# A change to a kernel

A Trainium2 kernel in raw Bass. Each change is traced through the code before it is run; then its result is given, and at the end why.

## The inputs

The reference program's inputs, by name, type and shape:

~~~text
x: float32 [64, 256, 256]
ctx_768: float32 [64, 77, 192]
L0_xattn_Wq: float32 [256, 512]
L0_xattn_Wk: float32 [192, 512]
L0_xattn_Wv: float32 [192, 512]
L0_xattn_Wo: float32 [512, 256]
L0_xattn_bo: float32 [256]
L0_ffn_sim_matrix: float32 [256, 16]
L0_ffn_gates: float32 [16]
L0_ffn_q_proj: float32 [16, 256, 64]
L0_ffn_k_proj: float32 [16, 256, 64]
L0_ffn_v_proj: float32 [16, 256, 64]
L0_ffn_o_proj: float32 [16, 64, 256]
~~~

## The kernel

This version passes the check below. Parts that the changes do not touch are left out, as marked.

~~~python
import concourse.bass as bass
from concourse import mybir
from concourse.alu_op_type import AluOpType as ALU
from contextlib import ExitStack
F32 = mybir.dt.float32
F32R = mybir.dt.float32r
U32 = mybir.dt.uint32
ACT = mybir.ActivationFunctionType
AX = mybir.AxisListType
def xattn_moe_kernel(nc, x, ctx_in, Wq, Wk, Wv, Wo, bo, sim_matrix, gates, q_proj, k_proj, v_proj, o_proj, out, rw_dram):
    B, T, C = x.shape
    NC, DC = ctx_in.shape[1:]
    P = 128
    NT = T // P
    CC = C // P
    INNER = Wq.shape[1]
    D = 64
    H = INNER // D
    HC = INNER // P
    GB = 3
# ... lines 21 to 25 left out
    PC = (HN + P - 1) // P
    REST = HN - (PC - 1) * P
    E = sim_matrix.shape[1]
    QKV = 3 * D
    EP = E // 2
    assert DC == P + D
    EPS = 1e-5
    TINY = 1e-12
    SCALE = D ** -0.5
    MASKED = -1e30
    BIG = 3e38
    A_ORDER = ("E0", "S0", "S1", "S2", "S3", "E1", "E2", "PT0", "PT1", "PT2", "E3", "M1", "XT", "M2", "M3", "Y", "L1", "L2")
# ... lines 38 to 44 left out
    SLOT = {job: slot for jobs in JOBS for slot, job in jobs.items()}
    OPENING = (("ct", 0), ("k", 0), ("k", 1), ("g", 0), ("g", 1), ("xT", 0), ("k", 2), ("g", 2), ("g", 3), ("k", 3), ("g", 4),
# ... lines 47 to 51 left out
    B_FILLS, B_BANKS = B_QKV + NT * EP, 3
    C_QK, C_S, C_PT, C_PV = 0, 1, 2, 3
    assert B_FILLS % B_BANKS == 0
    HB = H // 2
# ... lines 56 to 64 left out
    def at(per_batch, n, which):
        return per_batch * n + which + 1
    def on(n):
        return 0 <= n < B
    def job(i, slot):
        if slot not in JOBS[i % 3] or i < -1:
            return None
        kind, f = JOBS[i % 3][slot]
# ... lines 73 to 83 left out
        for at_step in range(-1, i + 1):
# ... lines 85 to 105 left out
    FIRST_Dblock = 6
# ... lines 107 to 110 left out
    with es:
        def sb(name, shape, dt=F32):
            return es.enter_context(nc.sbuf_tensor(name, shape, dt))
        def split(name, shape):
            return sb(name + "_hi", shape, F32R), sb(name + "_lo", shape, F32R)
        def sem(name):
            return es.enter_context(nc.semaphore(name))
        wq = sb("wq", [P, H, C], F32R)
# ... lines 119 to 122 left out
        wo2 = split("wo2", [P, EP, C])
        wsim = [t[:, :, 0:E] for t in wqkv]
        bo_all = sb("bo_all", [P, C])
        sig = sb("sig", [P, E])
        ident = sb("ident", [P, P])
        causal = sb("causal", [P, T])
        expo = sb("expo", [P, 2 * NT])
        iota = sb("iota", [P, E])
# ... lines 131 to 148 stand in the diff
        both = sb("both", [P, 2, 2, KP], F32R)
        only = sb("only", [P, 2, 2, KP], F32R)
        draft = sb("draft", [P, 2, 4 * C], F32R)
        gq = sb("gq", [P, HC, CC, 2, 2 * NC], F32R)
        uo = sb("uo", [P, PC, 2, C], F32R)
        s_max = sb("s_max", [P, 2 * NT, HB])
        pT_hi = sb("pT_hi", [P, PC * T], F32R)
        pT_lo = sb("pT_lo", [P, PC * T], F32R)
        pT = [w_[:, :].rearrange("p (a b) -> p a b", a=PC) for w_ in (pT_hi, pT_lo)]
        p_sum = sb("p_sum", [P, 2, 2, NT, HB])
# ... lines 159 to 183 left out
        x2n = mix[:, 2:2 + NT, :]
# ... lines 185 to 194 left out
        banks_b = [es.enter_context(nc.psum_tensor(f"bank_b{k}", [P, 512], F32)) for k in range(B_BANKS)]
        banks_c = [es.enter_context(nc.psum_tensor(f"bank_c{k}", [P, 512], F32)) for k in range(2)]
        def bank_a(slot):
            return banks_a[A_ORDER.index(slot) % A_BANKS]
        def first_bank(kind, f):
            return banks_a[OPENING.index((kind, f)) % A_BANKS]
        def bank_job(gm, kind, f):
# ... lines 202 to 209 stand in the diff
            return bank_a(f"PT{k}") if n else first_bank("pT", k)
        def bank_b(fill):
            return banks_b[fill % B_BANKS]
        def bank_y(n):
            return bank_a("Y") if n else banks_c[0]
        def bank_c(fill):
            return banks_c[{C_QK: 1, C_S: 0, C_PT: 1, C_PV: 0}[fill]]
        bank_rT = banks_c[0]
        def bank_y2(n, t):
            if n == B - 1:
                return (banks_c[1], banks_a[1])[t][:, 0:C]
            return (banks_a[0] if n == B - 2 else banks_c[1])[:, t * C:(t + 1) * C]
# ... lines 222 to 227 stand in the diff
        ct_fill, ct_hi, ct_evac = sem("ct_fill"), sem("ct_hi"), sem("ct_evac")
        kv_fill, kv_hi, kv_evac = sem("kv_fill"), sem("kv_hi"), sem("kv_evac")
        g_fill, g_hi, g_evac = sem("g_fill"), sem("g_hi"), sem("g_evac")
        u_fill, u_hi, u_evac = sem("u_fill"), sem("u_hi"), sem("u_evac")
        g_in, u_in = sem("g_in"), sem("u_in")
        draft_out = [sem(f"draft_out{k}") for k in range(FIRST_Dblock)]
        first_out = [sem(f"first_out{k}") for k in range(FIRST_Dblock)]
        wq_fill, wq_hi = sem("wq_fill"), sem("wq_hi")
        b_fill, b_hi, b_evac = sem("b_fill"), sem("b_hi"), sem("b_evac")
        rT_fill, y2_fill, y2_evac = sem("rT_fill"), sem("y2_fill"), sem("y2_evac")
        c_fill, c_hi, c_evac = sem("c_fill"), sem("c_hi"), sem("c_evac")
        x_in, ct_in, y_out = sem("x_in"), sem("ct_in"), sem("y_out")
# ... lines 240 to 246 stand in the diff
        top_ready, idx_ready = sem("top_ready"), sem("idx_ready")
        pool_step = sem("pool_step")
        g_ready, e_ready, w_ready, w_sum_ready = sem("g_ready"), sem("e_ready"), sem("w_ready"), sem("w_sum_ready")
        rw_ready, qkv_ready, v2_ready = sem("rw_ready"), sem("qkv_ready"), sem("v2_ready")
        rwT_ready, rwT_out, rw_all_in, aT2_ready = sem("rwT_ready"), sem("rwT_out"), sem("rw_all_in"), sem("aT2_ready")
# ... lines 252 to 269 stand in the diff
            eng.sem_inc(passed, 1)
        SP_COLS = EP * T // 2
# ... lines 272 to 274 left out
        E4 = E // 4
# ... lines 276 to 283 left out
        def output_piece(k):
            heads = slice(k * HB, (k + 1) * HB)
            hi = wo[:, heads, :].rearrange("p a b -> p (a b)")
# ... lines 287 to 291 left out
        def chunked_piece(dst, src, n):
            cols = n * src.shape[2]
            hi, lo = [t.rearrange("p a b -> p (a b)") for t in dst]
            return ([(lambda s: s[:, 0:cols].rearrange("p (a b) -> p a b", a=n), src)], [(hi, lambda s: s[:, 0:cols])],
                    [(lo, hi, lambda s: s[:, 0:cols])])
        def context_piece(dst, src):
            hi, lo = dst
# ... lines 299 to 303 left out
        wq_rows = rw_all[:, 0:EP // 2, :].rearrange("p a b -> p (a b)").rearrange("p (a i) -> p a i", a=CC)
# ... lines 305 to 316 left out
        STAGE = (0, 1, 2, 0, 1, 2, 0, 1, 2, 3, 4, 1, 3, 4, 1, 3)
# ... lines 318 to 322 left out
        @block.sync
        def _(sp):
# ... lines 325 to 332 stand in the diff
                rows = ctx_in[GB * gm:min(GB * gm + GB, B), :, :].rearrange("b k d -> (b k) d")
                for k in range(2):
                    keys = slice(k * TK, min((k + 1) * TK, rows.shape[0]))
                    count = keys.stop - keys.start
                    if count > 0:
                        sp.dma_start(ct[0:count, k, 0:DC], rows[keys, :]).then_inc(ct_in, 16)
                        sp.dma_start(ct[0:count, k, DC:2 * P], rows[keys, P:DC]).then_inc(ct_in, 16)
            def store_g(gm, f):
                sp.wait_ge(g_evac, at(H, gm, f))
# ... lines 342 to 346 left out
            def store_u(gm, f):
                hc, slot, at_k = f // 2, (H + f) % FIRST_Dblock, draft_of(gm, "u", f)
# ... lines 349 to 386 left out
            def store(n):
                if n < B - 1:
                    sp.wait_ge(y2_evac, at(1, n, 0))
                    sp.dma_start(out[n, :, :].rearrange("(t p) c -> p t c", p=P), y_tile(n)[:, :, :]).then_inc(y_out, 16)
                    return
                for t in range(NT):
                    sp.wait_ge(y2_evac, at(1, n, t))
                    sp.dma_start(out[n, t * P:(t + 1) * P, :], y[:, t, :]).then_inc(y_out, 16)
            load_ctx(0)
            def load_weights(pieces):
                for k in pieces:
                    held = [p for p in range(k) if STAGE[p] == STAGE[k]]
                    if held:
                        sp.wait_ge(wt_ready, held[-1] + 1)
                    elif STAGE[k] >= 3:
                        sp.wait_ge(wq_twice, 2 * CC)
                    for view, src in PIECES[k][0]:
# ... lines 404 to 416 stand in the diff
                    if kind == "g":
                        store_g(gm, f)
                    elif kind == "u":
                        store_u(gm, f)
            def step(i):
                if i % 3 == 2 and i // 3 + 3 < GROUPS:
                    load_ctx(i // 3 + 3)
                if i % 3 == 2 and on(i + 1):
                    load_u(i + 1)
                if on(i + 2):
                    load_g(i + 2)
                turn(i, "E1")
# ... lines 429 to 434 stand in the diff
                    load_u(i + 2)
                if on(i + 3):
# ... lines 437 to 461 left out
            turn(-1, "M1")
            turn(-1, "L1")
# ... lines 464 to 469 stand in the diff
            turn(0, "M1")
            load_weights((15,))
# ... lines 472 to 477 left out
            sp.wait_ge(y_out, 16 * (B - 1 + NT))
        @block.tensor
        def _(pe):
# ... lines 481 to 486 left out
            def freed(slot, i):
                for back in range(A_BANKS, 3 * len(A_ORDER), A_BANKS):
                    place = A_ORDER.index(slot) - back
                    held, at_step = A_ORDER[place % len(A_ORDER)], i + place // len(A_ORDER)
                    if held[:2] == "PT":
                        if on(at_step + 1) and at_step >= 0:
                            return pe.wait_ge(pt_evac, at(3, at_step + 1, int(held[2])))
# ... lines 494 to 512 stand in the diff
                else:
                    taken(f if kind == "ct" else 0, kind, f)
# ... lines 515 to 531 left out
                    else:
                        pe.wait_ge(b_evac, b_read(n - 1, fill - B_BANKS + B_FILLS))
# ... lines 534 to 546 stand in the diff
                pe.wait_ge(ct_in, 64 * full + 32 * (gm + 1 - full))
                for tile, count in tiles:
                    for k in range(2):
                        last = nc.tensor.transpose(bank_job(gm, "ct", 0)[:, k * KP + tile * TK:k * KP + tile * TK + count],
                                                   ct[0:count, tile, k * P:(k + 1) * P], ident[0:count, 0:count])
# ... lines 552 to 567 left out
            def j_g(gm, f):
                hc, cc = f // 2, f % 2
# ... lines 570 to 587 left out
            def a_s(n, j):
                half, t = j // 2, j % 2
# ... lines 590 to 600 left out
            def a_pT(n, k):
                if k == 0:
                    pe.wait_ge(p_ready, at(2, n, 1))
                for t, chunk in ([(0, c) for c in range(PC - 1)], [(t, PC - 1) for t in range(NT)], [(1, c) for c in range(PC - 1)])[k]:
                    rows, col = (REST, t) if chunk == PC - 1 else (P, chunk)
# ... lines 606 to 608 left out
            def a_y(n, t):
# ... lines 610 to 618 left out
                for chunk in range(PC):
                    rows = slice(0, REST if chunk == PC - 1 else P)
# ... lines 621 to 625 left out
            def query_weights():
                pe.wait_ge(wq_twice, 2 * CC)
                for k in range(HB):
                    for e in range(2):
                        for cc in range(CC):
                            last = nc.tensor.transpose((banks_b[1:3] + banks_c)[k][:, e * C + cc * P:e * C + (cc + 1) * P],
                                                       stage[1 + cc][:, (2 * k + e) * P:(2 * k + e + 1) * P], ident[:, :])
# ... lines 633 to 639 stand in the diff
                last.then_inc(b_fill, 1)
            def b_qkv(n, j):
                fill, ep, t = B_QKV + j, j // NT, j % NT
                ring_b(n, fill)
                weights(n, W_QKV + ep)
                if ep == 0:
                    if n == 0:
                        pe.wait_ge(sim_step, 5)
                    pe.wait_ge(b_evac, b_read(n, B_XT + t))
                lo = 0 if ep == 0 else E + 2 * ep * QKV
                cols = slice(lo, E + 2 * (ep + 1) * QKV)
                for cc in range(CC):
                    last = product(bank_b(fill)[:, 0:cols.stop - lo], part(x2T, slice(None), cc, slice(t * P, (t + 1) * P)),
                                   part(wqkv, slice(None), cc, cols), cc == 0, cc == CC - 1)
                last.then_inc(b_fill, 1)
# ... lines 655 to 690 left out
            def c_y(n, quarter):
                t, half = quarter // 2, quarter % 2
# ... lines 693 to 714 left out
            for k, (kind, f) in enumerate(OPENING):
# ... lines 716 to 724 left out
                    j_v(0, f)
                elif kind == "g":
# ... lines 727 to 739 stand in the diff
                    gm, kind, f = job(i, slot)
                    freed(slot, i)
# ... lines 742 to 751 left out
            def step(i):
                nxt, ahead, now, before, earlier = i + 2, i + 1, i, i - 1, i - 2
                def do(n, fn, *k):
                    if on(n):
                        fn(n, *k)
                def fill(slot, n, fn, *k):
                    if on(n):
                        freed(slot, i)
                        fn(n, *k)
# ... lines 761 to 788 left out
                turn(i, "E3")
                do(before, b_qkv, 15)
# ... lines 791 to 797 stand in the diff
                    c_y(B - 2, 0)
                    c_y(B - 2, 1)
# ... lines 800 to 834 left out
            for k in range(3):
                freed(f"PT{k}", 0)
                a_pT(1, k)
# ... lines 838 to 845 stand in the diff
            freed("Y", 0)
            a_y(1, 0)
# ... lines 848 to 853 left out
        def _(act):
            copy = ACT.Copy
            def split_weights(k):
                act.wait_ge(wt_in[STAGE[k]], 16 * loads_before(k))
                for hi, view in PIECES[k][1]:
                    last = nc.scalar.activation(hi, view(stage[STAGE[k]]), copy)
                last.then_inc(wt_hi, 1)
# ... lines 861 to 871 stand in the diff
                    act.wait_ge(pad_done, 2)
                src = bank_job(gm, "ct", 0)[:, 0:2 * KP].rearrange("p (a b) -> p a b", a=2)
                act.wait_ge(ct_fill, at(1, gm, 0))
                nc.scalar.activation(cT[0][:, 0, keys], src[:, 0, keys], copy)
                nc.scalar.activation(cT[0][0:D, 1, keys], src[0:D, 1, keys], copy)
                nc.scalar.activation(cT[1][D:P, 1, keys], src[D:P, 1, keys], copy).then_inc(ct_hi, 1)
            def stacks(src, k, cols):
# ... lines 879 to 881 left out
                nc.scalar.activation(both[0:D, k, 1, cols], src[D:P, cols], copy).then_inc(kv_hi, 1)
# ... lines 883 to 898 left out
            def draft_free(gm, kind, f):
                i, slot = step_of(gm, kind, f), SLOT[kind, f]
# ... lines 901 to 920 left out
            def first_g(f):
                slot = f % FIRST_Dblock
# ... lines 923 to 927 left out
                nc.scalar.activation(dst[:, 0, :, 1:GB], src[:, :, NC:KEYS].rearrange("p h (b k) -> p h b k", b=GB - 1), copy).then_inc(g_hi, 1)
            def j_u(gm, f):
# ... lines 930 to 932 left out
                else:
                    slot = (H + f) % FIRST_Dblock
                    act.wait_ge(first_out[slot], first_stored(H + f)[slot])
                    if f >= FIRST_Dblock and f % 2 == 0:
                        act.wait_ge(uo_rows[(f - FIRST_Dblock) // 2], 16 * len(first_rows(f - FIRST_Dblock)))
                    dst = first_dblock[slot][0:TK, :]
                dst = dst.rearrange("p (h l c) -> p l h c", h=2, l=2)
                nc.scalar.activation(dst[:, 0], bank_job(gm, "u", f)[0:TK, :].rearrange("p (h c) -> p h c", h=2), copy).then_inc(u_hi, 1)
            def a_exp(n, j):
                half, t = j // 2, j % 2
                act.wait_ge(s_max_ready, at(2 * NT, n, j))
# ... lines 944 to 950 stand in the diff
                if k == 1:
                    nc.scalar.activation(pT[0][0:REST, PC - 1, :], bank_pt(n, 1)[0:REST, 0:T], copy).then_inc(pt_hi, 1)
                else:
                    t = k // 2
                    nc.scalar.activation(pT[0][:, 0:PC - 1, t * P:(t + 1) * P],
                                         bank_pt(n, k)[:, :].rearrange("p (a b) -> p a b", a=PC - 1), copy).then_inc(pt_hi, 1)
            def b_xT(n, t):
                act.wait_ge(b_fill, b_at(n, B_XT + t))
                nc.scalar.activation(x2T[0][:, :, t * P:(t + 1) * P], bank_b(B_XT + t)[:, 0:CC * P].rearrange("p (a b) -> p a b", a=CC),
                                     copy).then_inc(b_hi, 1)
# ... lines 961 to 963 left out
            def b_first(n, t):
# ... lines 965 to 969 left out
                    act.wait_ge(qkv_ready, at(NT, n - 1, t))
                for e in range(2):
# ... lines 972 to 987 stand in the diff
                else:
# ... lines 989 to 995 stand in the diff
            def c_qk(n):
                src = bank_c(C_QK)[:, 0:T]
# ... lines 998 to 1000 left out
                nc.scalar.activation(q_rows[0:D, :], src[0:D, :], copy)
                nc.scalar.activation(k_hi[n][D:P, :], src[D:P, :], copy)
                nc.scalar.activation(q_stack[n][D:P, :], src[0:D, :], copy)
                nc.scalar.activation(k_stack[n][0:D, :], src[D:P, :], copy).then_inc(c_hi, 1)
            def c_exp(n):
                for t in range(NT):
                    keys = slice(t * P, t * P + (t + 1) * P)
                    act.wait_ge(c_evac, c_read(n, C_S) - NT + 1 + t)
                    nc.scalar.activation(p2[:, keys], p2[:, keys], ACT.Exp, bias=m2[:, t:t + 1], scale=-1.0,
                                         accum_out=p2_sum[:, 0, t:t + 1]).then_inc(p2_exp, 1)
# ... lines 1011 to 1022 left out
            def c_rw(n):
# ... lines 1024 to 1028 left out
                for k in range(2):
                    nc.scalar.dma_start(rw_all[k * D:(k + 1) * D, :, :],
                                        rw_dram[:, :].rearrange("(a k) t -> k a t", k=2)[k].partition_broadcast(D)).then_inc(rw_all_in, 16)
            def c_pv(n):
                act.wait_ge(c_fill, c_at(n, C_PV))
                nc.scalar.activation(aT2[:, :], bank_c(C_PV)[:, 0:T], copy).then_inc(aT2_ready, 1)
            def c_mix(n, j):
# ... lines 1036 to 1038 left out
                nc.scalar.activation(mixs[0][:, 2 * j:2 * j + 2, :], mix[:, 2 * j:2 * j + 2, :], copy).then_inc(mix_hi, 1)
            for kind, f in OPENING:
                if kind == "ct":
                    j_ct(f)
                    if f == 0:
                        split_weights(W_K)
                elif kind == "k":
# ... lines 1046 to 1052 stand in the diff
                    j_g(0, f)
                elif kind == "u":
                    j_u(0, f)
                elif kind == "xT":
                    a_xT(f)
                elif kind == "s":
# ... lines 1059 to 1066 stand in the diff
                    act.wait_ge(small_in, 48)
                    nc.scalar.activation(half_e[:, :], sig[:, :], ACT.Exp, scale=-1.0).then_inc(sig_step, 1)
            def turn(i, slot):
                if job(i, slot):
                    gm, kind, f = job(i, slot)
# ... lines 1072 to 1081 left out
            def step(i):
                nxt, ahead, now, before, earlier = i + 2, i + 1, i, i - 1, i - 2
                def do(n, fn, *k):
                    if on(n):
                        fn(n, *k)
# ... lines 1087 to 1093 left out
                turn(i, "E1")
                turn(i, "E2")
                do(ahead, a_pT, 0)
# ... lines 1097 to 1112 stand in the diff
                do(now, b_first, 1)
                turn(i, "L1")
                do(before, c_pv)
# ... lines 1116 to 1136 left out
            split_weights(9)
            turn(0, "E1")
            split_weights(10)
# ... lines 1140 to 1146 stand in the diff
            split_weights(12)
            a_xT(2)
# ... lines 1149 to 1157 left out
        def _(dve):
# ... lines 1159 to 1166 left out
            V.memset(q_rows.bitcast(F32)[D:P, :], 0.0).then_inc(pad_done, 1)
            def split_weights(k):
                dve.wait_ge(wt_hi, k + 1 if k < CC else k + 1 - CC)
                for lo, hi, view in PIECES[k][2]:
                    last = V.tensor_tensor(lo, view(stage[STAGE[k]]), hi.bitcast(F32), ALU.subtract)
# ... lines 1172 to 1182 stand in the diff
                    V.bn_stats(stats[k][:, t, :], src[:, t, :]).then_inc(ln_stats[k], 1)
                for t in range(NT):
                    dve.wait_ge(ln_stats[k], at(2 * NT, n, t))
                    apart(dve)
# ... lines 1187 to 1197 stand in the diff
                dve.wait_ge(x_in, 16 * (n + 1))
                ln_a(0, n, xt)
            def ln2_a(n):
                dve.wait_ge(y_evac, at(1, n, 0))
                ln_a(1, n, x2_tiles[n % 3])
            def b_norm(n, k):
                if k == 0:
                    dve.wait_ge(ln_pow[1], at(1, n, 0))
                    V.tensor_tensor(rn[:, 0, :], pow_out[1][:, 0, :], pow_out[1][:, 1, :], ALU.mult).then_inc(rn_step, 1)
# ... lines 1207 to 1209 left out
                else:
                    dve.wait_ge(rn_step, at(3, n, 1))
# ... lines 1212 to 1221 stand in the diff
                dve.wait_ge(ct_hi, at(1, gm, 0))
                for rows, k in ((slice(0, P), 0), (slice(0, D), 1)):
                    last = V.tensor_tensor(cT[1][rows, k, keys], src[rows, k, keys], cT[0].bitcast(F32)[rows, k, keys],
                                           ALU.subtract)
                last.then_inc(ct_evac, 1)
            def stacks(src, k, cols):
                for e, rows in enumerate((slice(0, D), slice(D, P))):
# ... lines 1229 to 1236 left out
            def first_g(f):
                src = bank_job(0, "g", f)[:, 0:2 * KP].rearrange("p (h x) -> p h x", h=2)
                hi, lo = [gq[:, f // 2, f % 2, k, :].rearrange("p (h k) -> p h k", h=2) for k in range(2)]
                V.tensor_tensor(lo, src[:, :, 0:NC], hi.bitcast(F32), ALU.subtract)
                dst = first_dblock[f % FIRST_Dblock][:, 0:GB * 4 * NC].rearrange("p (b l h k) -> p l h b k", b=GB, l=2, h=2)
                V.tensor_tensor(dst[:, 1, :, 1:GB], src[:, :, NC:KEYS].rearrange("p h (b k) -> p h b k", b=GB - 1),
                                dst[:, 0, :, 1:GB].bitcast(F32), ALU.subtract).then_inc(g_evac, 1)
            def j_g(gm, f):
# ... lines 1245 to 1250 left out
                V.tensor_tensor(dst[:, 1], src.rearrange("p h (b k) -> p h b k", b=GB), dst[:, 0].bitcast(F32),
                                ALU.subtract).then_inc(g_evac, 1)
            def j_u(gm, f):
                dve.wait_ge(u_hi, at(H, gm, f))
                dst = (dblock[draft_of(gm, "u", f)] if gm else first_dblock[(H + f) % FIRST_Dblock])[0:TK, :].rearrange("p (h l c) -> p l h c", h=2, l=2)
                V.tensor_tensor(dst[:, 1], bank_job(gm, "u", f)[0:TK, :].rearrange("p (h c) -> p h c", h=2), dst[:, 0].bitcast(F32),
                                ALU.subtract).then_inc(u_evac, 1)
# ... lines 1258 to 1264 stand in the diff
                    dve.wait_ge(p_ready, at(2, n - 1, half))
                V.reciprocal(p_sum[:, half, 1, :, :], p_sum[:, half, 0, :, :]).then_inc(p_sum_ready, 1)
            def a_pT(n, k):
                dve.wait_ge(pt_hi, at(3, n, k))
                if k == 1:
                    V.tensor_tensor(pT[1][0:REST, PC - 1, :], bank_pt(n, 1)[0:REST, 0:T], pT[0][0:REST, PC - 1, :].bitcast(F32),
                                    ALU.subtract).then_inc(pt_evac, 1)
                else:
                    cols = slice(k // 2 * P, (k // 2 + 1) * P)
                    V.tensor_tensor(pT[1][:, 0:PC - 1, cols], bank_pt(n, k)[:, :].rearrange("p (a b) -> p a b", a=PC - 1),
                                    pT[0][:, 0:PC - 1, cols].bitcast(F32), ALU.subtract).then_inc(pt_evac, 1)
            def a_y(n):
                dve.wait_ge(y_fill, at(1, n, 0))
                dve.wait_ge(xb_ready, at(1, n, 0))
                V.tensor_tensor(x2_tiles[n % 3][:, :, :].rearrange("p a b -> p (a b)"), bank_y(n)[:, :],
                                xb[:, :, :].rearrange("p a b -> p (a b)"), ALU.add).then_inc(y_evac, 1)
# ... lines 1281 to 1307 left out
            def b_qkv(n, j):
                fill, ep, t = B_QKV + j, j // NT, j % NT
                dve.wait_ge(b_fill, b_at(n, fill))
                for k in range(2):
                    e = 2 * ep + k
                    src = bank_b(fill)[:, k * QKV:(k + 1) * QKV]
                    if ep == 1:
                        dve.wait_ge(acc_opened, at(NT, n, t))
                    else:
                        dve.wait_ge(b_evac, b_read(n, fill - NT) - 1 + k)
                    V.scalar_tensor_tensor(acc[:, t, k, :], src, rw[:, t, e:e + 1], acc[:, t, k, :],
                                           ALU.mult, ALU.add).then_inc(b_evac, 1)
# ... lines 1320 to 1327 left out
            def c_s(n):
                dve.wait_ge(c_fill, c_at(n, C_S))
                apart(dve)
                for t in range(NT):
                    keys = slice(t * P, t * P + (t + 1) * P)
                    V.tensor_tensor_reduce(out=p2[:, keys], in0=bank_c(C_S)[:, keys], in1=causal[:, T - (t + 1) * P:T],
                                           scale=-SCALE, scalar=BIG, op0=ALU.add, op1=ALU.min,
                                           accum_out=m2[:, t:t + 1]).then_inc(c_evac, 1)
# ... lines 1336 to 1377 left out
            def step(i):
                nxt, ahead, now, before, earlier = i + 2, i + 1, i, i - 1, i - 2
                def do(n, fn, *k):
                    if on(n):
                        fn(n, *k)
# ... lines 1383 to 1410 left out
                do(before, b_qkv, 15)
                turn(i, "E3")
# ... lines 1413 to 1431 stand in the diff
                do(now, b_qkv, 3)
                do(before, c_mix, 0)
# ... lines 1434 to 1444 left out
            def sim_squares():
                dve.wait_ge(small_in, 48)
                V.tensor_tensor(sim_sq[:, :, :], sim_raw[:, :, :], sim_raw[:, :, :], ALU.mult).then_inc(sim_step, 1)
# ... lines 1448 to 1466 left out
            for kind, f in OPENING:
# ... lines 1468 to 1480 left out
                    if f == 7:
                        sim_squares()
# ... lines 1483 to 1488 stand in the diff
                    if f == 2:
                        sim_sums()
# ... lines 1491 to 1531 left out
            b_qkv(0, 3)
            split_weights(11)
# ... lines 1534 to 1541 stand in the diff
            a_y(1)
            turn(0, "L1")
# ... lines 1544 to 1549 left out
        def _(pool):
            G = nc.gpsimd
            CHAIN = 9
            G.memset(ident[:, :], 0.0).then_inc(pool_step, 1)
            G.memset(causal[:, :], 0.0).then_inc(pool_step, 1)
            G.iota(iota_i[:, :], pattern=[[1, E]], base=0, channel_multiplier=0).then_inc(pool_step, 1)
# ... lines 1556 to 1558 left out
            G.affine_select(out=causal[:, :], in_=causal[:, :], compare_op=ALU.is_ge, fill=MASKED, base=P,
                            pattern=[[-1, T]], channel_multiplier=1).then_inc(pool_step, 1)
            G.tensor_copy(iota[:, :], iota_i[:, :]).then_inc(pool_step, 1)
# ... lines 1562 to 1564 left out
            pool.wait_ge(wq_in, 16)
            for cc in range(CC):
                for r in range(2):
                    G.tensor_copy(stage[1 + cc][:, 0:SP_COLS].rearrange("p (h k d) -> p h k d", h=H, k=2)[:, :, r, :],
                                  wq_rows[:, cc, :].rearrange("p (h d) -> p h d", h=H)).then_inc(wq_twice, 1)
# ... lines 1570 to 1586 stand in the diff
                    pool.wait_ge(small_in, 48)
                else:
                    pool.wait_ge(y_evac, at(1, n - 1, 0))
                G.tensor_tensor(xb[:, :, :], xt[:, :, :], bo_all[:, :].unsqueeze(1).to_broadcast([P, NT, C]),
                                ALU.add).then_inc(xb_ready, 1)
            def b_route_1(n):
                pool.wait_ge(top_ready, at(4, n, 3))
                apart(pool)
                G.tensor_scalar(z_top[:, :], top[:, :, 0], 0.0, None, ALU.max).then_inc(pool_step, 1)
                G.tensor_scalar(g[:, :, :], z[:, :, :], 0.0, None, ALU.max).then_inc(pool_step, 1)
                G.tensor_scalar(busy[:, :], top[:, :, 0], 0.0, 2.0 * E, ALU.is_gt, ALU.mult).then_inc(pool_step, 1)
                G.tensor_scalar(act_on[:, :, :], z[:, :, :], 0.0, None, ALU.is_gt).then_inc(pool_step, 1)
                pool.wait_ge(pool_step, chain(n, 1))
                G.tensor_tensor(g[:, :, :], g[:, :, :], z_top[:, :].unsqueeze(2).to_broadcast([P, NT, E]),
                                ALU.subtract).then_inc(g_ready, 1)
# ... lines 1602 to 1655 left out
            def step(i):
                nxt, ahead, now, before, earlier = i + 2, i + 1, i, i - 1, i - 2
                def do(n, fn, *k):
                    if on(n):
                        fn(n, *k)
# ... lines 1661 to 1713 left out
~~~

## The check

Each version is built for the chip and then run in the instruction-level simulator with its race detector on. The run must end, and the outputs must be finite and agree with the reference within bounds. A version can fail by a data race, a semaphore race, a deadlock, NaN or inf, wrong values, a read of memory that it has not written, or a refusal by the build. The simulator fills memory that was never written with NaN and refuses most reads of bytes that still belong to an earlier tile.

## Change 1, to the kernel above

~~~diff
--- before.py
+++ after.py
@@ -131,18 +131,20 @@
         xt = sb("xt", [P, NT, C])
         xb = sb("xb", [P, NT, C])
         probs = sb("probs", [P, NT, HN])
-        xn = probs[:, :, :].rearrange("p t c -> p (t c)")[:, 0:NT * C].rearrange("p (t c) -> p t c", t=NT)
         x2_first = sb("x2_first", [P, NT, C])
         late_tiles = sb("late_tiles", [P, 2 * NT * C + T])
         x2_tiles = [x2_first, *[late_tiles[:, k * NT * C:(k + 1) * NT * C].rearrange("p (t c) -> p t c", t=NT) for k in range(2)]]
         aT2 = late_tiles[:, 2 * NT * C:]
+        x_cols, x_later = [probs[:, :, :].rearrange("p t c -> p (t c)")[:, s * CC * T:(s + 1) * CC * T] for s in range(2)]
+        TB = T // 32
+        x_first = x2_first[:, :, :].rearrange("p t c -> p (t c)")
         stats = [sb(f"stats{k}", [P, NT, 6]) for k in (1, 2)]
         mv = [sb(f"mv{k}", [P, NT, 2]) for k in (1, 2)]
         pow_in = [sb(f"pow_in{k}", [P, 2, NT]) for k in (1, 2)]
         pow_out = [sb(f"pow_out{k}", [P, 2, NT]) for k in (1, 2)]
         rn = sb("rn", [P, 3, NT])
-        minus = [sb(f"minus{k}", [P, NT]) for k in (1, 2)]
-        shift = [sb(f"shift{k}", [P, NT]) for k in (1, 2)]
+        minus = sb("minus", [P, NT])
+        shift = sb("shift", [P, NT])
         ct = sb("ct", [TK, 2, 2 * P])
         xT = split("xT", [P, CC, T])
         cT = split("cT", [P, 2, KP])
@@ -202,8 +204,8 @@
             if kind == "ct":
                 return first_bank(kind, gm) if gm < 2 else bank_a(SLOT[kind, f])
             return bank_a(SLOT[kind, f]) if gm else first_bank(kind, f)
-        def bank_xt(n):
-            return bank_a("XT") if n > 1 else first_bank("xT", n)
+        def x_blocks(n):
+            return x_first if n == 1 else x_later
         def bank_s(n, j):
             return bank_a(f"S{j}") if n > 1 else first_bank("s", 2 * NT * n + j)
         def bank_pt(n, k):
@@ -222,6 +224,7 @@
         def y_tile(n):
             return x2_tiles[n % 3] if n == B - 2 else y
         xt_fill, xt_hi, xt_evac = sem("xt_fill"), sem("xt_hi"), sem("xt_evac")
+        xt_in, s_top = [sem(f"xt_in{k}") for k in range(2)], sem("s_top")
         s_fill = sem("s_fill")
         pt_fill, pt_hi, pt_evac = sem("pt_fill"), sem("pt_hi"), sem("pt_evac")
         y_fill, y_evac = sem("y_fill"), sem("y_evac")
@@ -240,7 +243,7 @@
         ln_stats = [sem(f"ln_stats{k}") for k in (1, 2)]
         ln_var = [sem(f"ln_var{k}") for k in (1, 2)]
         ln_pow = [sem(f"ln_pow{k}") for k in (1, 2)]
-        ln_done = [sem(f"ln_done{k}") for k in (1, 2)]
+        ln2_done, ln2_shift = sem("ln2_done"), sem("ln2_shift")
         rn_step = sem("rn_step")
         xb_ready = sem("xb_ready")
         s_max_ready, p_exp, p_sum_ready, p_ready = sem("s_max_ready"), sem("p_exp"), sem("p_sum_ready"), sem("p_ready")
@@ -252,18 +255,19 @@
         p2_exp, p2_sum_ready, p2_ready = sem("p2_exp"), sem("p2_sum_ready"), sem("p2_ready")
         mix_ready, mix_hi, mix_lo, last_lo = sem("mix_ready"), sem("mix_hi"), sem("mix_lo"), sem("last_lo")
         wq_in, wq_twice = sem("wq_in"), sem("wq_twice")
+        wq_sum, wq_mean_ready = sem("wq_sum"), sem("wq_mean_ready")
         consts, wt_in, wt_hi, wt_ready = sem("consts"), [sem(f"wt_in{k}") for k in range(5)], sem("wt_hi"), sem("wt_ready")
         small_in, sig_step, sim_step, sim_norm = sem("small_in"), sem("sig_step"), sem("sim_step"), sem("sim_norm")
         pad_done = sem("pad_done")
         uo_rows = [sem(f"uo_rows{k}") for k in range(HB)]
         acc_opened = sem("acc_opened")
-        ln_shift = [sem(f"ln_shift{k}") for k in (1, 2)]
         passed = sem("passed")
         setup = acc[:, :, :, :].rearrange("p a b c -> p (a b c)")
         ones = setup[:, 0:P]
         sim_raw, sim_sq = [setup[:, P + k * CC * E:P + (k + 1) * CC * E].rearrange("p (a b) -> p a b", a=CC) for k in range(2)]
         sim_n, half_e, iota_i = [setup[:, P + (2 * CC + k) * E:P + (2 * CC + k + 1) * E] for k in range(3)]
         iota_i = iota_i.bitcast(mybir.dt.int32)
+        wq_mean = setup[:, P + (2 * CC + 3) * E:P + (2 * CC + 3) * E + H]
         g_dram = nc.dram_tensor("g_dram", (GROUPS, GB, P, HC * CC * 2 * 2 * NC), F32, kind="Internal").ap()
         u_dram = nc.dram_tensor("u_dram", (GROUPS, GB, HN, 2 * C), F32, kind="Internal").ap()
         def apart(eng):
@@ -325,8 +329,14 @@
             def load_x(n):
                 if n:
                     sp.wait_ge(xb_ready, at(1, n - 1, 0))
-                    sp.wait_ge(ln_done[0], at(NT, n - 1, NT - 1))
+                    sp.wait_ge(ln_stats[0], at(2 * NT, n - 1, NT - 1))
                 sp.dma_start(xt[:, :, :], x[n, :, :].rearrange("(t p) c -> p t c", p=P)).then_inc(x_in, 16)
+            def load_blocks(n):
+                if n > 1:
+                    sp.wait_ge(pt_fill, at(3, n - 1, 2))
+                for k in range(4):
+                    sp.dma_start(x_blocks(n)[k * 32:(k + 1) * 32, :].rearrange("p (k c) -> p k c", k=TB),
+                                 x[n, :, :].rearrange("(k s) c -> s k c", s=32)[:, :, k * C // 4:(k + 1) * C // 4]).then_inc(xt_in[n % 2], 16)
             def load_ctx(gm):
                 if gm:
                     sp.wait_ge(ct_fill, at(1, gm - 1, 0))
@@ -404,13 +414,15 @@
                         sp.dma_start(view(stage[STAGE[k]]), src).then_inc(wt_in[STAGE[k]], 16)
             load_weights(range(0, 1))
             load_x(0)
-            sp.dma_start(wq_rows[:, :, :], Wq.rearrange("(a p) i -> p a i", p=P)).then_inc(wq_in, 16)
+            sp.dma_start(wq_rows[:, :, :], Wq.rearrange("(p a) i -> p a i", a=CC)).then_inc(wq_in, 16)
             load_weights(range(3, 4))
+            load_blocks(0)
             load_ctx(1)
             load_weights(range(4, 6))
             sp.dma_start(sim_raw[:, :, :], sim_matrix.rearrange("(p a) e -> p a e", a=CC)).then_inc(small_in, 16)
             sp.dma_start(sig[:, :], gates.partition_broadcast(P)).then_inc(small_in, 16)
             sp.dma_start(bo_all[:, :], bo.partition_broadcast(P)).then_inc(small_in, 16)
+            load_blocks(1)
             def turn(i, slot):
                 if job(i, slot):
                     gm, kind, f = job(i, slot)
@@ -429,6 +441,8 @@
                 if on(i - 2):
                     store(i - 2)
                 turn(i, "E2")
+                if on(i + 2):
+                    load_blocks(i + 2)
                 turn(i, "E3")
                 turn(i, "M1")
                 if i % 3 != 1 and on(i + 2):
@@ -464,6 +478,7 @@
             turn(-1, "L2")
             load_weights((12,))
             turn(0, "E1")
+            load_blocks(2)
             load_weights((13,))
             load_weights((14,))
             turn(0, "E3")
@@ -494,19 +509,16 @@
                     elif held == "Y":
                         if on(at_step + 1) and at_step >= 0:
                             return pe.wait_ge(y_evac, at(1, at_step + 1, 0))
-                    elif held == "XT":
-                        if on(at_step + 2) and at_step >= 0:
-                            return pe.wait_ge(xt_evac, at(1, at_step + 2, 0))
                     elif held[0] == "S":
                         if on(at_step + 1) and at_step >= 1:
                             return pe.wait_ge(p_exp, at(2 * NT, at_step + 1, int(held[1])))
                     elif job(at_step, held):
                         return taken(*job(at_step, held))
-                return first_taken(*[held for held in OPENING if first_bank(*held) is bank_a(slot)][-1])
+                return first_taken(*[held for held in OPENING if held[0] != "xT" and first_bank(*held) is bank_a(slot)][-1])
             def first_taken(kind, f):
                 if kind == "xT":
-                    pe.wait_ge(xt_evac, at(1, f, 0))
-                elif kind == "s":
+                    return
+                if kind == "s":
                     pe.wait_ge(p_exp, at(2 * NT, f // (2 * NT), f % (2 * NT)))
                 elif kind == "pT":
                     pe.wait_ge(pt_evac, at(3, 0, f))
@@ -534,13 +546,6 @@
             def weights(n, piece):
                 if n == 0:
                     pe.wait_ge(wt_ready, piece + 1)
-            def a_xT(n):
-                pe.wait_ge(ln_done[0], at(NT, n, NT - 1))
-                for cc in range(CC):
-                    for t in range(NT):
-                        last = nc.tensor.transpose(bank_xt(n)[:, cc * T + t * P:cc * T + (t + 1) * P],
-                                                   xn[:, t, cc * P:(cc + 1) * P], ident[:, :])
-                last.then_inc(xt_fill, 1)
             def j_ct(gm):
                 tiles = ((0, TK), (1, KEYS - TK))
                 full = min(gm + 1, B // GB)
@@ -633,7 +638,7 @@
                     last.then_inc(wq_fill, 1)
             def b_xT(n, t):
                 ring_b(n, B_XT + t)
-                pe.wait_ge(ln_done[1], at(NT, n, NT - 1))
+                pe.wait_ge(ln2_done, at(NT, n, NT - 1))
                 for cc in range(CC):
                     last = nc.tensor.transpose(bank_b(B_XT + t)[:, cc * P:(cc + 1) * P],
                                                x2n[:, t, :].rearrange("p (q a) -> p a q", a=CC)[:, cc, :], ident[:, :])
@@ -727,13 +732,11 @@
                     j_g(0, f)
                 elif kind == "u":
                     j_u(0, f)
-                elif kind == "xT":
-                    a_xT(f)
                 elif kind == "s":
                     a_s(f // (2 * NT), f % (2 * NT))
                     if f == 1:
                         sim_norms()
-                else:
+                elif kind == "pT":
                     a_pT(0, f)
             def turn(i, slot):
                 if job(i, slot):
@@ -791,7 +794,6 @@
                 do(now, b_xT, 0)
                 do(now, b_xT, 1)
                 turn(i, "M1")
-                fill("XT", nxt, a_xT)
                 turn(i, "M2")
                 do(before, c_qk)
                 if i == B:
@@ -838,8 +840,6 @@
             b_qkv(0, 3)
             turn(0, "E3")
             turn(0, "M1")
-            freed("XT", 0)
-            a_xT(2)
             b_qkv(0, 4)
             turn(0, "M2")
             b_qkv(0, 5)
@@ -861,11 +861,16 @@
             def query_weights():
                 for k in range(HB):
                     act.wait_ge(wq_fill, k + 1)
-                    nc.scalar.activation(wq[:, 2 * k:2 * k + 2, :].rearrange("p a b -> p (a b)"), (banks_b[1:3] + banks_c)[k][:, :], copy,
-                                         scale=SCALE).then_inc(wq_hi, 1)
+                    act.wait_ge(wq_mean_ready, k + 1)
+                    for e in range(2):
+                        last = nc.scalar.activation(wq[:, 2 * k + e, :], (banks_b[1:3] + banks_c)[k][:, e * C:(e + 1) * C], ACT.Identity,
+                                                    bias=wq_mean[:, 2 * k + e:2 * k + e + 1])
+                    last.then_inc(wq_hi, 1)
             def a_xT(n):
                 act.wait_ge(xt_fill, at(1, n, 0))
-                nc.scalar.activation(xT[0][:, :, :].rearrange("p a b -> p (a b)"), bank_xt(n)[:, :], copy).then_inc(xt_hi, 1)
+                if n:
+                    act.wait_ge(s_fill, at(2 * NT, n - 1, 2 * NT - 1))
+                nc.scalar.activation(xT[0][:, :, :].rearrange("p a b -> p (a b)"), x_cols, copy).then_inc(xt_hi, 1)
             keys = slice(0, KEYS)
             def j_ct(gm):
                 if gm == 0:
@@ -944,7 +949,7 @@
                 for k in range(HB):
                     h = half * HB + k
                     last = nc.scalar.activation(probs[:, t, h * NC:(h + 1) * NC], bank_s(n, j)[:, k * NC:(k + 1) * NC], ACT.Exp,
-                                                bias=s_max[:, j, k:k + 1], accum_out=p_sum[:, half, 0, t, k:k + 1])
+                                                bias=s_max[:, j, k:k + 1], scale=pow_out[0][:, 0, t:t + 1], accum_out=p_sum[:, half, 0, t, k:k + 1])
                 last.then_inc(p_exp, 1)
             def a_pT(n, k):
                 act.wait_ge(pt_fill, at(3, n, k))
@@ -972,16 +977,6 @@
                     last = nc.scalar.activation(acc[:, t, e, :], bank_b(B_QKV + t)[:, E + e * QKV:E + (e + 1) * QKV], copy,
                                                 scale=rw[:, t, e:e + 1])
                 last.then_inc(acc_opened, 1)
-            def ln_b(k, n, src, dst):
-                act.wait_ge(ln_shift[k], at(1, n, 0))
-                for t in range(NT):
-                    nc.scalar.activation(dst[:, t, :], src[:, t, :], ACT.Identity, bias=shift[k][:, t:t + 1],
-                                         scale=pow_out[k][:, 0, t:t + 1]).then_inc(ln_done[k], 1)
-            def ln1_b(n):
-                if n:
-                    act.wait_ge(xt_fill, at(1, n - 1, 0))
-                    act.wait_ge(pt_fill, at(3, n - 1, 2))
-                ln_b(0, n, xt, xn)
             def ln2_b(n):
                 if n:
                     act.wait_ge(b_fill, b_at(n - 1, B_XT + 1))
@@ -989,7 +984,10 @@
                     act.wait_ge(wt_ready, 6 + 1)
                 if n > 1:
                     act.wait_ge(mix_lo, at(4, n - 2, 1))
-                ln_b(1, n, x2_tiles[n % 3], x2n)
+                act.wait_ge(ln2_shift, at(1, n, 0))
+                for t in range(NT):
+                    nc.scalar.activation(x2n[:, t, :], x2_tiles[n % 3][:, t, :], ACT.Identity, bias=shift[:, t:t + 1],
+                                         scale=pow_out[1][:, 0, t:t + 1]).then_inc(ln2_done, 1)
             def c_part(n, fill, dst, src):
                 act.wait_ge(c_fill, c_at(n, fill))
                 nc.scalar.activation(dst, src, copy).then_inc(c_hi, 1)
@@ -1046,7 +1044,6 @@
                     j_k(0, f)
                     if f == 1:
                         query_weights()
-                        ln1_b(0)
                 elif kind == "v":
                     j_v(0, f)
                 elif kind == "g":
@@ -1059,8 +1056,6 @@
                     a_exp(f // (2 * NT), f % (2 * NT))
                 elif kind == "pT":
                     a_pT(0, f)
-                    if f == 2:
-                        ln1_b(1)
                 for k in SPLIT_HI.get((kind, f), ()):
                     split_weights(k)
                 if (kind, f) == ("s", 3):
@@ -1097,16 +1092,15 @@
                 do(ahead, a_pT, 1)
                 do(before, c_rw)
                 do(ahead, a_pT, 2)
-                do(nxt, ln1_b)
                 turn(i, "E3")
                 do(now, b_xT, 0)
                 do(now, b_xT, 1)
                 turn(i, "M1")
-                do(nxt, a_xT)
                 do(before, c_qk)
                 turn(i, "M2")
                 do(before, c_exp)
                 do(now, b_exp)
+                do(nxt, a_xT)
                 turn(i, "M3")
                 do(now, b_first, 0)
                 do(before, c_pT)
@@ -1140,7 +1134,6 @@
             turn(0, "E2")
             for k in range(3):
                 a_pT(1, k)
-            ln1_b(2)
             split_weights(11)
             turn(0, "E3")
             turn(0, "M1")
@@ -1172,11 +1165,18 @@
                 last.then_inc(wt_ready, 1)
             def query_weights():
                 for k in range(HB):
+                    dve.wait_ge(wq_fill, k + 1)
+                    mean = wq_mean[:, 2 * k:2 * k + 2]
+                    V.tensor_reduce(mean, (banks_b[1:3] + banks_c)[k][:, :].rearrange("p (e c) -> p e c", e=2), AX.X, ALU.add,
+                                    negate=True).then_inc(wq_sum, 1)
+                    dve.wait_ge(wq_sum, k + 1)
+                    V.tensor_scalar(mean, mean, 1.0 / C, None, ALU.mult).then_inc(wq_mean_ready, 1)
+                for k in range(HB):
                     dve.wait_ge(wq_hi, k + 1)
                     for e, rows in enumerate((slice(D, P), slice(0, D))):
                         lo = wq[rows, 2 * k + e, :]
-                        last = V.scalar_tensor_tensor(lo, (banks_b[1:3] + banks_c)[k][rows, e * C:(e + 1) * C], SCALE, lo.bitcast(F32),
-                                                      ALU.mult, ALU.subtract)
+                        last = V.scalar_tensor_tensor(lo, (banks_b[1:3] + banks_c)[k][rows, e * C:(e + 1) * C],
+                                                      wq_mean[rows, 2 * k + e:2 * k + e + 1], lo.bitcast(F32), ALU.add, ALU.subtract)
                 last.then_inc(wt_ready, 2)
             def ln_a(k, n, src):
                 for t in range(NT):
@@ -1187,11 +1187,11 @@
                     V.bn_aggr(mv[k][:, t, :], stats[k][:, t, :]).then_inc(ln_stats[k], 1)
                 dve.wait_ge(ln_stats[k], at(2 * NT, n, 2 * NT - 1))
                 if n:
-                    dve.wait_ge(ln_shift[k], at(1, n - 1, 0))
-                V.tensor_scalar(minus[k][:, :], mv[k][:, :, 0], -1.0, None, ALU.mult).then_inc(ln_var[k], 1)
+                    dve.wait_ge(ln_pow[0] if k == 0 else ln2_shift, at(1, n - 1, 0))
                 if k == 0:
-                    V.tensor_scalar(pow_in[k][:, 0, :], mv[k][:, :, 1], EPS, None, ALU.add).then_inc(ln_var[k], 1)
-                else:
+                    V.tensor_scalar(pow_in[k][:, 0, :], mv[k][:, :, 1], EPS, float(D), ALU.add, ALU.mult).then_inc(ln_var[k], 1)
+                else:
+                    V.tensor_scalar(minus[:, :], mv[k][:, :, 0], -1.0, None, ALU.mult).then_inc(ln_var[k], 1)
                     V.tensor_scalar(pow_in[k][:, 0, :], mv[k][:, :, 1], EPS, None, ALU.add).then_inc(ln_var[k], 1)
                     V.tensor_scalar(pow_in[k][:, 1, :], mv[k][:, :, 1], float(C), None, ALU.mult).then_inc(ln_var[k], 1)
             def ln1_a(n):
@@ -1212,10 +1212,16 @@
                     V.reciprocal(rn[:, 2, :], rn[:, 1, :]).then_inc(rn_step, 1)
             def flat(pair, *at_):
                 return [t[at_].rearrange("p a b -> p (a b)") for t in pair]
+            def a_blocks(n):
+                dve.wait_ge(xt_in[n % 2], 64 * (n // 2 + 1))
+                if n:
+                    dve.wait_ge(pt_fill, at(3, n - 1, 2))
+                V.transpose(x_cols.rearrange("p (a k s) -> p a k s", a=CC, k=TB),
+                            x_blocks(n).rearrange("p (k r a) -> p a k r", k=TB, a=CC)).then_inc(xt_fill, 1)
             def a_xT(n):
                 hi, lo = flat(xT, slice(None), slice(None), slice(None))
                 dve.wait_ge(xt_hi, at(1, n, 0))
-                V.tensor_tensor(lo, bank_xt(n)[:, :], hi.bitcast(F32), ALU.subtract).then_inc(xt_evac, 1)
+                V.tensor_tensor(lo, x_cols, hi.bitcast(F32), ALU.subtract).then_inc(xt_evac, 1)
             keys = slice(0, KEYS)
             def j_ct(gm):
                 src = bank_job(gm, "ct", 0)[:, 0:2 * KP].rearrange("p (a b) -> p a b", a=2)
@@ -1258,7 +1264,10 @@
             def a_s(n, j):
                 dve.wait_ge(s_fill, at(2 * NT, n, j))
                 V.tensor_reduce(s_max[:, j, :], bank_s(n, j)[:, 0:HB * NC].rearrange("p (a b) -> p a b", a=HB), AX.X, ALU.max,
-                                negate=True).then_inc(s_max_ready, 1)
+                                negate=True).then_inc(s_top, 1)
+                dve.wait_ge(ln_pow[0], at(1, n, 0))
+                dve.wait_ge(s_top, at(2 * NT, n, j))
+                V.tensor_scalar(s_max[:, j, :], s_max[:, j, :], pow_out[0][:, 0, j % 2:j % 2 + 1], None, ALU.mult).then_inc(s_max_ready, 1)
             def a_psum(n, half):
                 dve.wait_ge(p_exp, at(2 * NT, n, 2 * half + 1))
                 if n:
@@ -1413,19 +1422,20 @@
                 do(now, b_xT, 0)
                 do(now, b_xT, 1)
                 turn(i, "M1")
-                do(nxt, a_xT)
                 do(now, b_z, 0)
                 do(before, c_qk)
                 do(now, b_z, 1)
                 do(now, b_top)
                 do(now, b_index)
                 do(before, c_s)
+                do(nxt, a_blocks)
                 do(before, c_p)
                 if i == B:
                     c_y(B - 2)
                 do(now, b_wsum)
                 turn(i, "M2")
                 do(ahead, a_y)
+                do(nxt, a_xT)
                 turn(i, "M3")
                 do(before, c_pT)
                 do(now, b_qkv, 2)
@@ -1483,6 +1493,7 @@
                 elif kind == "u":
                     j_u(0, f)
                 elif kind == "xT":
+                    a_blocks(f)
                     a_xT(f)
                 elif kind == "s":
                     a_s(f // (2 * NT), f % (2 * NT))
@@ -1534,8 +1545,9 @@
             turn(0, "E3")
             turn(0, "M1")
             split_weights(12)
+            a_blocks(2)
+            b_qkv(0, 4)
             a_xT(2)
-            b_qkv(0, 4)
             turn(0, "M2")
             split_weights(13)
             b_qkv(0, 5)
@@ -1570,17 +1582,20 @@
             def chain(n, which):
                 return CHAIN * n + which + 1 + START
             def power(n, k):
-                pool.wait_ge(ln_var[k], at(k + 2, n, k + 1))
+                pool.wait_ge(ln_var[k], at(2 * k + 1, n, 2 * k))
                 m = (k + 1) * NT
                 src = pow_in[k][:, :, :].rearrange("p a b -> p (a b)")[:, 0:m]
                 dst = pow_out[k][:, :, :].rearrange("p a b -> p (a b)")[:, 0:m]
                 if n:
-                    pool.wait_ge(ln_done[k], at(NT, n - 1, NT - 1))
-                    if k == 1:
+                    if k == 0:
+                        pool.wait_ge(p_exp, at(2 * NT, n - 1, 2 * NT - 1))
+                    else:
+                        pool.wait_ge(ln2_done, at(NT, n - 1, NT - 1))
                         pool.wait_ge(rn_step, at(3, n - 1, 0))
                 G.tensor_tensor(dst, src, expo[:, 0:m], ALU.pow).then_inc(ln_pow[k], 1)
-                pool.wait_ge(ln_pow[k], at(1, n, 0))
-                G.tensor_tensor(shift[k][:, :], minus[k][:, :], pow_out[k][:, 0, :], ALU.mult).then_inc(ln_shift[k], 1)
+                if k == 1:
+                    pool.wait_ge(ln_pow[k], at(1, n, 0))
+                    G.tensor_tensor(shift[:, :], minus[:, :], pow_out[k][:, 0, :], ALU.mult).then_inc(ln2_shift, 1)
             def a_xb(n):
                 pool.wait_ge(x_in, 16 * (n + 1))
                 if n == 0:
~~~

### Trace

1. Hunks in order.
 - Allocation: `xn` goes. `x_cols` and `x_later` become the first and second 512-column parts of `probs`, and `x_first` is a flat view of `x2_first`. `minus` and `shift` become single tensors.
 - Helpers: `x_blocks` replaces `bank_xt`.
 - Semaphores: `xt_in[2]`, `s_top`, `ln2_done`, `ln2_shift`, `wq_sum`, `wq_mean_ready` arrive; both `ln_done` and both `ln_shift` go. `wq_mean` sits in `setup`.
 - SP: `load_x` waits on `ln_stats`, `load_blocks` is new, and the Wq row order changes.
 - PE: `a_xT` goes, and bank bookkeeping skips xT.
 - ACT: query weights are centred by a bias, `a_xT` reads `x_cols`, exp takes a scale, `ln1_b` goes.
 - DVE: mean sums, one `ln_var[0]` step, `a_blocks`, scaled `s_max`, new step order.
 - Pool: `power` has new waits and computes shift only for k=1.

2. Shapes. `bank_y` spans NT*C = 512 and `b_qkv` reaches j=15, so NT=2, C=256, CC=2, T=256, EP=8, E=16 fit. `banks_b[1:3] + banks_c` is four banks for HB=4, so H=8. `wq_mean` ends at 128+7·16+8 = 248 columns of `setup`. `acc` is indexed `[t, k, :]` with widths 2, 2 and 192, giving 768, and `iota_i` ends exactly where `wq_mean` begins. The two `probs` parts need 1024 columns. HN is printed only by name, but the split assumes NT*HN is at least that.

3. Is the transpose laid out correctly? `load_blocks` puts `x[32k+s, 64q+c]` at partition 32q+s, column 64k+c. The input view `(k r a) -> p a k r` takes c=2r+a. The Trainium skill's VectorE page says this engine transposes 32×32 blocks independently, each staying in its place. Partition 32q+r then holds `x[32k+s, 64q+2r+a]` at (a,k,s): channel 2p+a. Wq is loaded by `"(p a) i -> p a i"`, also channel 2p+a, so both sides of the contraction agree. The output's k,s is the row number in order. Input and output are [128,2,8,32] F32 in SBUF, in different column ranges. Whether the builder takes the stepped view is not shown; the pattern fits three free dimensions.

4. Is the arithmetic the same? Centring Wq over its channels (free axis C after the transpose, `-1/C` times the sum) equals subtracting the mean of x. `(var+EPS)*64` to the power -0.5 is rstd/8, which is rstd·SCALE, so dropping `SCALE` from `wq` balances. `s_max` is -max, times a positive factor, and exp applies the same factor with j%2 = t. Low parts are `(src+mean)-hi`, matching the bias form in ACT. No value drift follows.

5. Query weights. DVE waits `wq_fill` k+1, reduces bank k, waits `wq_sum` k+1, scales, and increments `wq_mean_ready`. ACT reads bank k only after that, and DVE returns only after `wq_hi` k+1, so DVE and ACT never share a bank. Could DVE reach this block behind something ACT does later? Piece 3's count `wt_ready` 4 needs the +2 from this block first, so it precedes DVE's split 3. ACT places it after `j_k(0,1)`. DVE's first loop needs only PE. No cycle appears.

6. Blocks, first trips. `load_blocks(0)` writes `x_later` with four increments: `xt_in[0]`=64. `a_blocks(0)` waits 64. exp(0) overwrites `probs` only after s_fill, which needs the xT operand; the wait inside `a_s` is left out, but xt_evac is still incremented once per batch. n=1 lands in `x2_first`, with `xt_in[1]`=64; `a_blocks(1)` waits pt_fill 3, so the transposes of `probs` are done before `x_cols` is rewritten. The old ACT `ln1_b(1)` came after pT 2, and PE's xT 1 depended on it, so that position already follows pT 2 in OPENING. `a_y(0)` writes `x2_first` later on the same DVE queue, behind DVE's wait for `xt_hi` in `a_xT(1)`.

7. Later trips. n=2: SP waits pt_fill 6, then loads `x_later`; DVE waits `xt_in[0]` 128 and pt_fill 6. Two loads on one semaphore are separated by pt_fill(n-1), which lies behind `a_blocks(n-2)`, so no early count can satisfy a wait. n=3 uses `xt_in[1]` 128. The last batch repeats this; `on(i+2)` guards it.

8. Does rewriting `xT` race the matmuls? Previously xt_fill came from PE behind its scores. Now ACT has `act.wait_ge(s_fill, at(2 * NT, n - 1, 2 * NT - 1))`: 4 for n=1, 8 for n=2. DVE's low write waits `xt_hi`, after that. It closes there.

9. `x_cols` reads: ACT waits xt_fill from the transpose, and DVE reads after `xt_hi`. exp(n) lies behind `xt_evac` through the scores. `s_max` scaling waits both `ln_pow[0]` and `s_top`, so its same-engine read-after-write is covered as the VectorE page requires.

10. `pow_out[0]`: Pool rewrites it after `p_exp` 4n, behind both the exp reads and the DVE scaling. `pow_in[0]` is rewritten after `ln_pow[0]` n. Counts: k=0 waits at(1,n,0) with one increment; k=1 waits at(3,n,2) with three. Can the later Pool wait deadlock? power(n,0) now needs exp(n-1), which needs power(n-1,0), not itself. Pool's step order is left out, but no printed exp wait depends on Pool work following power(n,0).

11. `load_x` waits at(4,n-1,1): both `bn_stats` precede the aggregates, and xb_ready covers Pool's read. `xt` has no other reader after `ln1_b` went.

12. Bank bookkeeping. `freed` on "XT" finds no job there and goes one ring turn further back; the opening list excludes xT. `first_taken` returns for xT, so reuse depends on the wait made at xT's own place, since PE is in order. That loop's head is left out, but the xT entry is still iterated.

13. Cycles in a step. DVE runs `c_s`, `a_blocks(nxt)`, `c_p`, M2, `a_y`, `a_xT`. ACT runs M2, `c_exp` (needs `c_s`), `b_exp`, `a_xT`. Each wait points to something earlier on the other queue. SP's load follows E2 and needs only PE's pT(i+1). In the opening step 0, `load_blocks(2)` precedes loads 13 and 14, and DVE needs only split 12 before `a_blocks(2)`, so it proceeds.

14. The riskiest access is the `probs` overlay: `x_cols` and `x_later` rewritten while pT may still read. The pt_fill waits in both `load_blocks` and `a_blocks` close it. Remaining doubt is Pool's unseen order and the builder's view of the transpose. The forecast is a pass.

Verdict before the run: it passes the check (chance of passing: 79 in 100).

### Result

The version passed the check. It also gave the right result on a Trainium2 chip.

## Why change 1 passed

A near version failed with a semaphore race:

~~~text
SemaphoreRace: SP (I-83) increments semaphore 103:xt_in from 64 to 80 and is not ordered after DVE (I-31752)'s wait for it >= 64, which can be met by SP (I-65) (incremented it to 16), SP (I-66) (incremented it to 32), SP (I-67) (incremented it to 48), SP (I-68) (incremented it to 64) and also by SP (I-66) (incremented it to 32), SP (I-67) (incremented it to 48), SP (I-68) (incremented it to 64) and this update: on hardware the wait may pass after either.
~~~

From that version to this one:

~~~diff
--- before.py
+++ after.py
@@ -225,5 +225,5 @@
             return x2_tiles[n % 3] if n == B - 2 else y
         xt_fill, xt_hi, xt_evac = sem("xt_fill"), sem("xt_hi"), sem("xt_evac")
-        xt_in, s_top = sem("xt_in"), sem("s_top")
+        xt_in, s_top = [sem(f"xt_in{k}") for k in range(2)], sem("s_top")
         s_fill = sem("s_fill")
         pt_fill, pt_hi, pt_evac = sem("pt_fill"), sem("pt_hi"), sem("pt_evac")
@@ -337,5 +337,5 @@
                 for k in range(4):
                     sp.dma_start(x_blocks(n)[k * 32:(k + 1) * 32, :].rearrange("p (k c) -> p k c", k=TB),
-                                 x[n, :, :].rearrange("(k s) c -> s k c", s=32)[:, :, k * C // 4:(k + 1) * C // 4]).then_inc(xt_in, 16)
+                                 x[n, :, :].rearrange("(k s) c -> s k c", s=32)[:, :, k * C // 4:(k + 1) * C // 4]).then_inc(xt_in[n % 2], 16)
             def load_ctx(gm):
                 if gm:
@@ -1214,5 +1214,5 @@
                 return [t[at_].rearrange("p a b -> p (a b)") for t in pair]
             def a_blocks(n):
-                dve.wait_ge(xt_in, 64 * (n + 1))
+                dve.wait_ge(xt_in[n % 2], 64 * (n // 2 + 1))
                 if n:
                     dve.wait_ge(pt_fill, at(3, n - 1, 2))
~~~

The easiest place to break is the count behind `a_blocks`. `load_blocks` issues four DMAs of 16, and its only wait is under `if n > 1:`, so loads 0 and 1 can be in flight together. The passing version counts them apart, with `.then_inc(xt_in[n % 2], 16)` and `dve.wait_ge(xt_in[n % 2], 64 * (n // 2 + 1))`. `a_blocks(0)` needs 64 on `xt_in[0]`, which only load 0's four DMAs can supply; load 1 makes 64 on `xt_in[1]`.

The near version had one `xt_in`. Its message names I-83 taking it from 64 to 80. In place of I-65, that update could join I-66 to I-68 to meet the wait for 64; I-83 is likely load 1's first DMA. The DMA page gives the same rule for the chip: two DMAs in flight on one semaphore can satisfy a wait before the earlier has landed. The near version on a chip: not run.

Reuse by parity also holds. Load 2 waits for `pt_fill` 6, which follows batch 1's scores and so `a_blocks(1)` and, earlier on the DVE queue, `a_blocks(0)`. The wait of `a_blocks(2)` for 128 on `xt_in[0]` therefore sees loads 0 and 2 complete.

The same `pt_fill` waits protect the two separate parts of `probs` that `x_later` and `x_cols` overlay.

The trace in hindsight. Step 7 holds: loads of one parity are separated by `pt_fill`, with targets 128 for n=2 and n=3. Step 6 gives each of the first two loads its own 64, though no step says that those two are unordered with each other.



Step 4 assumed the exponent held in `expo`, which is not printed. Steps 6, 10 and 12 leaned on left-out parts of `a_s`, Pool's step order and the opening loop's head. Step 3 left the builder's acceptance of the stepped transpose view open. The pass settles that acceptance and Pool's order for the simulator; the correct chip result supports the transpose layout there.

To carry over. When a change adds prefetch DMAs, find the first two loads that no wait orders and check that no wait counts only one of them on a semaphore that both raise; then check that each reuse of a semaphore follows the earlier wait on it or the increments that this wait counted.
